# Two-block transformer with multi-head attention, routed tree projections, gated feed-forward

A Trainium2 kernel in raw Bass, and a series of changes to it. Each change is traced through the code, then its result is given.

The kernel runs as a row of phases, each a function with its own `Mem` buffers and an `nc.Block` in which each engine that the phase uses has its own program. `load_weights` loads and transposes weights and builds the relative-bias table; `project_heads` writes q and k to DRAM in three bf16 parts; `attend_heads` runs 64 head and batch groups over four rotating `qS` and `kS` buffers. `trees` does three rounds of a split-precision two-layer product, with hidden chunks in `psH` and outputs in `psO`, and `attend_wide` attends with the full width. No tile scheduler orders the engines: each producer raises a counting semaphore on the instruction that completes the data, and each consumer waits for a count worked out from the chunk index. The same counts, read the other way, keep a double-buffered slot from being overwritten before its readers are done.

## The inputs

The reference program's inputs, by name, type and shape:

~~~text
L0_attn_x: float32 [4, 1024, 128]
L0_attn_Wq: float32 [128, 128]
L0_attn_bq: float32 [128]
L0_attn_Wk: float32 [128, 128]
L0_attn_bk: float32 [128]
L0_attn_Wv: float32 [128, 128]
L0_attn_bv: float32 [128]
L0_attn_Wo: float32 [128, 128]
L0_attn_bo: float32 [128]
L0_attn_rel_emb: float32 [32, 16]
L0_ffn_q_node_w: float32 [15, 128]
L0_ffn_q_node_b: float32 [15]
L0_ffn_q_w1: float32 [16, 128, 64]
L0_ffn_q_b1: float32 [16, 64]
L0_ffn_q_w2: float32 [16, 64, 128]
L0_ffn_q_b2: float32 [16, 128]
L0_ffn_k_node_w: float32 [15, 128]
L0_ffn_k_node_b: float32 [15]
L0_ffn_k_w1: float32 [16, 128, 64]
L0_ffn_k_b1: float32 [16, 64]
L0_ffn_k_w2: float32 [16, 64, 128]
L0_ffn_k_b2: float32 [16, 128]
L0_ffn_v_node_w: float32 [15, 128]
L0_ffn_v_node_b: float32 [15]
L0_ffn_v_w1: float32 [16, 128, 64]
L0_ffn_v_b1: float32 [16, 64]
L0_ffn_v_w2: float32 [16, 64, 128]
L0_ffn_v_b2: float32 [16, 128]
L1_attn_Wq: float32 [128, 128]
L1_attn_Wk: float32 [128, 128]
L1_attn_Wv: float32 [128, 128]
L1_ffn_W_r: float32 [128, 128]
L1_ffn_W_k: float32 [128, 128]
L1_ffn_W_v: float32 [128, 128]
L1_ffn_mu_r: float32 [128]
L1_ffn_mu_k: float32 [128]
~~~

## The kernel

This version passes the check below. Parts that the changes do not touch are left out, as marked.

~~~python
from contextlib import ExitStack
import concourse.bass as bass
from concourse import mybir
ALU = mybir.AluOpType
ACT = mybir.ActivationFunctionType
AXX = mybir.AxisListType.X
F32, F32R = mybir.dt.float32, mybir.dt.float32r
BF16 = mybir.dt.bfloat16
P = 128
B = 4
T = 1024
D = 128
HEADS = 16
HD = D // HEADS
NT = B * T // P
TPB = T // P
CH = 512
TPC = CH // P
CPB = T // CH
NCH = B * T // CH
EPS = 1e-5
PARTS = 3
SROWS = PARTS * PARTS * HD
MROW = 96
HSZ = PARTS * HD * T
BUCKETS = 32
MAX_DIST = 128
NEAR = 2 * P
ERW = 3 * P
NEG = -1.0e30
HEAD_SCALE = HD ** -0.5
LEAVES = 16
NODES = 15
DEPTH = 4
LW = 64
FF = 3
HID = LEAVES * LW // P
SELROW = 64
VW = 32
class Mem:
    def __init__(self, nc, ctx, tag):
        self.nc, self.ctx, self.tag = nc, ctx, tag
    def sb(self, name, shape, dt=F32):
        return self.ctx.enter_context(self.nc.sbuf_tensor(f"{self.tag}_{name}", shape, dt))
    def ps(self, name, shape, dt=F32):
        return self.ctx.enter_context(self.nc.psum_tensor(f"{self.tag}_{name}", shape, dt))
    def sem(self, name):
        return self.nc.alloc_semaphore(name=f"{self.tag}_{name}")
class Steps:
    def __init__(self, eng, sem, base=0):
        self.eng, self.sem, self.base, self.n = eng, sem, base, 0
    def did(self, ins):
        self.n += 1
        return ins.then_inc(self.sem, 1)
    def settle(self):
        self.eng.wait_ge(self.sem, self.base + self.n)
    def settle_alone(self, passed):
        wait_alone(self.eng, self.sem, self.base + self.n, passed)
def wait_alone(eng, sem, value, passed):
    eng.wait_ge(sem, value)
    eng.sem_inc(passed, 1)
def load_weights(nc, m, g, ins):
# ... lines 63 to 72 left out
    psW = m.ps("psW", [P, 8, D])
    psN = m.ps("psN", [P, 512])
    psE = m.ps("psE", [P, 512])
    psF = [m.ps(f"psF{i}", [P, CH]) for i in range(2)]
    flipped, flip_taken = m.sem("flipped"), m.sem("flip_taken")
    loaded_x, loaded_w, loaded_misc = m.sem("loaded_x"), m.sem("loaded_w"), m.sem("loaded_misc")
    loaded_b2 = m.sem("loaded_b2")
    made, zeroed = m.sem("made"), m.sem("zeroed")
    transposed, bias_ready, erow_ready = m.sem("transposed"), m.sem("bias_ready"), m.sem("erow_ready")
    erow_stored, eb_loaded = m.sem("erow_stored"), m.sem("eb_loaded")
    copied, split = m.sem("copied"), m.sem("split")
    squares = ["L0_attn_Wq", "L0_attn_Wk", "L0_attn_Wv", "L0_attn_Wo", "L1_ffn_W_r", "L1_ffn_W_k", "L1_ffn_W_v"]
    def bcast(name, parts=P):
# ... lines 86 to 90 left out
    def column(name):
        return ins[name].rearrange("(d o) -> d o", o=1)
    W_N = len(squares) + FF
    with nc.Block() as block:
        @block.sync
        def _(sp):
            for i, name in enumerate(squares):
                sp.dma_start(wnat[:, i, :], ins[name]).then_inc(loaded_w, 16)
            for f, n in enumerate("qkv"):
                sp.dma_start(nodes_nat[f * NODES:(f + 1) * NODES, :], ins[f"L0_ffn_{n}_node_w"]).then_inc(loaded_w, 16)
            sp.dma_start(rel[:, :], ins["L0_attn_rel_emb"]).then_inc(loaded_misc, 16)
            sp.dma_start(onehot[:, :], ins["bucket_onehot"]).then_inc(loaded_misc, 16)
            x_t = ins["L0_attn_x"].rearrange("b (t p) d -> p (b t) d", p=P)
            for b in range(B):
                sp.dma_start(g["x"][:, b * TPB:(b + 1) * TPB, :], x_t[:, b * TPB:(b + 1) * TPB, :]).then_inc(loaded_x, 16)
            for i, name in enumerate(["L1_attn_Wq", "L1_attn_Wk", "L1_attn_Wv"]):
                sp.dma_start(g["w_c"][:, i, :], ins[name]).then_inc(loaded_x, 16)
            sp.wait_ge(loaded_w, 16 * W_N)
            sp.wait_ge(loaded_x, 16 * (B + 3))
            sp.wait_ge(erow_ready, 2)
            sp.dma_start(g["erow_dram"], erow[:, :]).then_inc(erow_stored, 16)
            sp.wait_ge(erow_stored, 16)
            sp.dma_start(ebrev[:, :, :], bass.AP(g["erow_dram"].tensor, 0, [[1, P], [ERW, HEADS], [1, NEAR]])).then_inc(eb_loaded, 16)
        @block.scalar
        def _(act):
            n = 0
            with nc.allow_non_contiguous_dma(reason="columns of biases, once"):
                for i, name in enumerate(["L0_attn_bq", "L0_attn_bk"]):
                    act.dma_start(g["bias_qk"][:, i:i + 1], column(name)).then_inc(loaded_misc, 16)
                for i, name in enumerate(["L1_ffn_mu_r", "L1_ffn_mu_k"]):
                    act.dma_start(g["mu"][:, i:i + 1], column(name)).then_inc(loaded_misc, 16)
                for f, nm in enumerate("qkv"):
                    act.dma_start(g["b1"][:, f, :], ins[f"L0_ffn_{nm}_b1"].rearrange("(m l) h -> (l h) m", l=2)).then_inc(loaded_misc, 16)
            act.dma_start(g["bv"][:, :], bcast("L0_attn_bv")).then_inc(loaded_misc, 16)
            act.dma_start(g["bo"][:, :], bcast("L0_attn_bo")).then_inc(loaded_misc, 16)
            for f, nm in enumerate("qkv"):
                act.dma_start(g["node_b"][:, f * NODES:(f + 1) * NODES], bcast(f"L0_ffn_{nm}_node_b")).then_inc(loaded_misc, 16)
                act.dma_start(g["w1"][:, f, :].rearrange("d (l h) -> d l h", l=LEAVES), ins[f"L0_ffn_{nm}_w1"].rearrange("l d h -> d l h")).then_inc(loaded_misc, 16)
                act.dma_start(g["w2"][:, f, :, :], ins[f"L0_ffn_{nm}_w2"].rearrange("(m l) h o -> (l h) m o", l=2)).then_inc(loaded_misc, 16)
            act.wait_ge(zeroed, 1)
            for f, nm in enumerate("qkv"):
                r = SELROW + f * LEAVES
                act.dma_start(b2f[r:r + LEAVES, f, :], ins[f"L0_ffn_{nm}_b2"]).then_inc(loaded_b2, 16)
            act.wait_ge(bias_ready, 1)
            act.activation(erow[:, :], psE[0:HEADS, 0:ERW], ACT.Exp, scale=HEAD_SCALE).then_inc(erow_ready, 1)
            act.wait_ge(transposed, 1)
            act.activation(g["w_a"][:, :, :], psW[:, 0:4, :], ACT.Copy).then_inc(copied, 1)
            act.activation(g["w_d"][:, :, :], psW[:, 4:7, :], ACT.Copy).then_inc(copied, 1)
            act.activation(g["node_wT"][:, :], psN[:, 0:FF * NODES], ACT.Copy).then_inc(copied, 1)
            act.wait_ge(copied, 3)
            for i in range(HEADS // 2):
                act.wait_ge(flipped, i + 1)
                act.activation(g["ebias"][:, 2 * i:2 * i + 2, :].rearrange("p h q -> p (h q)"), psF[i % 2][:, :], ACT.Copy).then_inc(flip_taken, 1)
            act.wait_ge(flip_taken, HEADS // 2)
            act.wait_ge(loaded_misc, 16 * (2 + 7 + 2 + 3 * FF))
        @block.gpsimd
        def _(pool):
            st = Steps(pool, made)
            st.did(pool.memset(identf[:, :], 0.0))
            st.did(pool.memset(g["identb"][:, :], 0.0))
            st.did(pool.memset(flip[:, :], 0.0))
# ... lines 152 to 174 left out
        def _(dve):
            dve.memset(b2f[:, :, :], 0.0).then_inc(zeroed, 1)
            st = Steps(dve, split)
            st.did(dve.memset(g["selT"][:, :], 0.0))
            dve.wait_ge(erow_ready, 1)
            dve.memset(erow[:, 0:P - 1], 0.0).then_inc(erow_ready, 1)
            dve.wait_ge(loaded_b2, 16 * FF)
            dve.wait_ge(zeroed, 1)
            for i in range(PARTS):
                src = b2f if i == 0 else b2d
                st.did(dve.tensor_copy(g["b2p"][:, i, :, :], src[:, :, :]))
                st.settle()
                if i < PARTS - 1:
                    st.did(dve.tensor_tensor(b2d[:, :, :], src[:, :, :], g["b2p"][:, i, :, :], ALU.subtract))
                    st.settle()
        @block.tensor
        def _(pe):
            pe.wait_ge(loaded_misc, 16 * (2 + 7 + 2 + 3 * FF))
            pe.matmul(psE[0:HEADS, 0:ERW], rel[:, :], onehot[:, :], start=True, stop=True).then_inc(bias_ready, 1)
            pe.wait_ge(made, 10)
            pe.wait_ge(loaded_w, 16 * W_N)
            for i in range(7):
                pe.transpose(psW[:, i, :], wnat[:, i, :], identf[:, :])
            pe.transpose(psN[:, 0:FF * NODES], nodes_nat[:, :], identf[0:FF * NODES, 0:FF * NODES]).then_inc(transposed, 1)
            pe.wait_ge(eb_loaded, 16)
            for i in range(HEADS // 2):
                if i >= 2:
                    pe.wait_ge(flip_taken, i - 1)
                pe.matmul(psF[i % 2][:, :], flip[:, :], ebrev[:, 2 * i:2 * i + 2, :].rearrange("p h q -> p (h q)"), start=True, stop=True).then_inc(flipped, 1)
def pipeline(eng, stages, count=NCH):
    most = max(lag for _, lag in stages)
    start = most + 2 + most % 2
# ... lines 207 to 220 left out
class Norm:
    STATS, SCALE = TPC + TPC, 4
# ... lines 223 to 239 left out
    def take_root(self, act, c, u):
        act.wait_ge(self.var_ready, c + 1)
        act.activation(self.root[:, u, :], self.var[:, u, :], ACT.Sqrt).then_inc(self.root_ready, 1)
    def scale(self, dve, c, u, transposed, early):
        st = Steps(dve, self.scale_steps, c * self.SCALE)
        r, t = self.newton[:, u, 0, :], self.newton[:, u, 1, :]
# ... lines 246 to 260 left out
def project_heads(nc, m, g, w, biased):
# ... lines 262 to 274 left out
    STORES = 2 * PARTS
    with nc.Block() as block:
        @block.vector
        def _(dve):
            def statistics(c, u, early):
                norm.statistics(dve, c, u)
            def scale(c, u, early):
                norm.scale(dve, c, u, transposed, early)
            def values(c, u, early):
                dve.wait_ge(qkv_done, c + 1)
                v_all = g["v_all"][:, :, :, :].rearrange("p h (c t) e -> p h c t e", t=TPC)
                for t in range(TPC):
                    vout = v_all[:, :, c, t, :]
                    vin = psV[u][:, t, :].rearrange("p (h e) -> p h e", h=HEADS)
                    if biased:
                        last = dve.tensor_tensor(vout, vin, g["bv"][:, :].rearrange("p (h e) -> p h e", h=HEADS), ALU.add)
                    else:
                        last = dve.tensor_copy(vout, vin)
                last.then_inc(v_taken, 1)
            def lows(c, u, early):
                dve.wait_ge(mid_ready, c + 1)
                dve.tensor_tensor(parts[u][:, :, 2, :], rest[:, u], parts[u][:, :, 1, :], ALU.subtract).then_inc(lo_ready, 1)
            pipeline(dve, [(scale, 1), (statistics, 0), (values, 3), (lows, 4)])
        @block.gpsimd
        def _(pool):
            def rests(c, u, early):
                wait_alone(pool, hi_ready, c + 1, passed)
                pool.tensor_tensor(rest[:, u], qk[:, u], parts[u][:, :, 0, :], ALU.subtract).then_inc(rest_ready, 1)
            pipeline(pool, [(rests, 3)])
        @block.scalar
        def _(act):
            def root(c, u, early):
                norm.take_root(act, c, u)
            def turned(c, u, early):
                act.wait_ge(transposed, c + 1)
                if not early:
                    act.wait_ge(qkv_done, c - 1)
                act.activation(xnT[:, u, :], psT[u][:, :], ACT.Copy).then_inc(xnT_ready, 1)
            def highs(c, u, early):
                act.wait_ge(qkv_done, c + 1)
                if not early:
                    act.wait_ge(rest_ready, c - 1)
                for i in range(2):
                    if biased:
                        ins = act.activation(qk[:, u, i, :], psQK[u][:, i, :], ACT.Identity, bias=g["bias_qk"][:, i:i + 1])
                    else:
                        ins = act.activation(qk[:, u, i, :], psQK[u][:, i, :], ACT.Copy, scale=HEAD_SCALE if i == 0 else 1.0)
                ins.then_inc(qk_ready, 1)
                act.wait_ge(qk_ready, c + 1)
                if not early:
                    act.wait_ge(stored[u], (c - u) * (8 * STORES))
                act.activation(parts[u][:, :, 0, :], qk[:, u], ACT.Copy).then_inc(hi_ready, 1)
            def mids(c, u, early):
                act.wait_ge(rest_ready, c + 1)
                act.activation(parts[u][:, :, 1, :], rest[:, u], ACT.Copy).then_inc(mid_ready, 1)
            pipeline(act, [(turned, 1), (root, 0), (highs, 3), (mids, 4)])
        @block.tensor
        def _(pe):
            def turn(c, u, early):
                pe.wait_ge(norm.xn_ready, c + 1)
                if not early:
                    pe.wait_ge(xnT_ready, c - 1)
                for t in range(TPC):
                    last = pe.transpose(psT[u][:, t * P:(t + 1) * P], norm.xn[:, u, t, :], g["identf"][:, :])
                last.then_inc(transposed, 1)
            def project(c, u, early):
                pe.wait_ge(xnT_ready, c + 1)
                if not early:
                    pe.wait_ge(qk_ready, c - 1)
                    pe.wait_ge(v_taken, c - 1)
                for i in range(2):
                    pe.matmul(psQK[u][:, i, :], w[:, i, :], xnT[:, u, :], start=True, stop=True)
                for t in range(TPC):
                    last = pe.matmul(psV[u][:, t, :], xnT[:, u, t * P:(t + 1) * P], w[:, 2, :], start=True, stop=True)
                last.then_inc(qkv_done, 1)
            pipeline(pe, [(turn, 1), (project, 2)])
        @block.sync
        def _(sp):
            def store(part, ready):
                def run(c, u, early):
                    sp.wait_ge(ready, c + 1)
                    at = (c - u) * (HSZ // 2) + u * CH
                    q = bass.AP(g["q_dram"].tensor, at + part * HD * T, [[B * HSZ, HEADS], [T, HD], [1, CH]])
                    sp.dma_start(q, parts[u][:, 0, part, :]).then_inc(stored[u], 16)
                    k = bass.AP(g["k_dram"].tensor, at + part * T, [[B * HSZ, HEADS], [PARTS * T, HD], [1, CH]])
                    sp.dma_start(k, parts[u][:, 1, part, :]).then_inc(stored[u], 16)
                return run
            pipeline(sp, [(store(0, hi_ready), 0), (store(1, mid_ready), 1), (store(2, lo_ready), 1)])
            for u in range(2):
                sp.wait_ge(stored[u], 16 * STORES * NCH // 2)
def attend_heads(nc, m, g, causal):
    SUMMED = TPB // 2
    ORDER = list(range(TPB)) if causal else [4, 5, 6, 0, 1, 2, 3, 7]
    def sums_before(k):
        return sum(qb < SUMMED for qb in ORDER[:k])
    NG = HEADS * B
    LAG = 3
    ROWS_AT = LAG
    halves = [[h for h in range(2) if (h + 1) * CH > kb * P] for kb in range(TPB)]
    first_unit = [sum(len(x) for x in halves[:kb]) for kb in range(TPB + 1)]
    UNITS = first_unit[-1]
    NS = 3
# ... lines 377 to 390 left out
    NMP = 2 if causal else 3
# ... lines 392 to 416 left out
    pv_done, o_taken = m.sem("pv_done"), m.sem("o_taken")
    def program(eng, step):
        for u in range(B):
            step(u, u, u)
        with eng.Fori(1, HEADS - 1) as h:
            for u in range(B):
                step(h * B + u, u, None)
        for u in range(B):
            step(NG - B + u, u, NG - B + u)
    with nc.Block() as block:
        @block.sync
        def _(sp):
            sp.wait_ge(cleared, 1)
            def load_s(n, u):
                q = bass.AP(g["q_dram"].tensor, n * HSZ, [[T, PARTS * HD], [0, PARTS], [1, T]])
                sp.dma_start(qS[u][0:SROWS, :], q).then_inc(s_loaded[u], 16)
                k = bass.AP(g["k_dram"].tensor, n * HSZ, [[0, PARTS], [T, HD * PARTS], [1, T]])
                sp.dma_start(kS[u][0:SROWS, :], k).then_inc(s_loaded[u], 16)
            def load_r(n, u):
                sp.wait_ge(rows_taken, n + 1)
                sp.dma_start(qS[u][MROW:MROW + NMP, :].rearrange("s (q w) -> s q w", w=P), mrow[u % 2][:, :]).then_inc(r_loaded[u], 16)
            for n in range(3):
                load_s(n, n)
            load_r(0, 0)
            def step(n, u, known):
                if known is None or known < NG - 3:
                    if known != 0:
                        sp.wait_ge(scores_done, n * UNITS)
                    load_s(n + 3, (u + 3) % B)
                if known is None or known < NG - 1:
                    load_r(n + 1, (u + 1) % B)
                if known != 0:
                    sp.wait_ge(o_taken, n)
                    sp.dma_start(store_at(n - 1), oT[(u + 1) % 2][:, :]).then_inc(o_stored[(u + 1) % 2], 16)
            def store_at(n):
                return bass.AP(g["o_dram"].tensor, n * (VW * T), [[2 * P, 4], [T, VW], [1, 2 * P]])
            program(sp, step)
            sp.wait_ge(o_taken, NG)
            sp.dma_start(store_at(NG - 1), oT[1][:, :]).then_inc(o_stored[1], 16)
            for p in range(2):
                sp.wait_ge(o_stored[p], 16 * NG // 2)
        @block.vector
        def _(dve):
            for u in range(B):
                dve.memset(qS[u][:, :].bitcast(F32), 0.0)
                last = dve.memset(kS[u][:, :], 1.0)
            last.then_inc(cleared, 1)
            def maxima(n, p, static):
                for k in range(TPB):
                    qb = ORDER[k]
                    dve.wait_ge(maxima_done, n * TPB + k + 1)
                    w = (qb + 1) * P if causal else T
                    if k == 0 and (static is None or static >= 2):
# ... lines 470 to 479 left out
                dve.wait_ge(nm_hi, n + 1)
                dve.scalar_tensor_tensor(nm[:, p, 1, :], mx[:, p, :], -1.0, nm[:, p, 0, :], ALU.mult, ALU.subtract).then_inc(nm_ready, 1)
            for n in range(2):
                maxima(n, n, n)
# ... lines 484 to 488 left out
        def _(pool):
# ... lines 490 to 502 left out
            def stage_v(n, p):
                src = g["v_all"][:, :, :, :].rearrange("p h (b t) e -> p (h b) t e", b=B)[:, n, :, :]
                ins = pool.tensor_copy(v_ones[p][:, :, 0:HD], src)
                if not causal:
                    ins = pool.tensor_copy(v_only[p][:, :, 0:HD], src)
                ins.then_inc(v_staged, 1)
            def minus_maxima(n, p, static):
                st = Steps(pool, nm_steps, n * 3)
# ... lines 511 to 518 left out
                st.settle_alone(passed)
                pool.tensor_tensor(nm[:, p, 2, :], nm_rest[:, p, :], nm[:, p, 1, :], ALU.subtract).then_inc(nm_ready, 1)
            def keep_later(n, p):
                pool.wait_ge(later_done, (n + 1) * SUMMED)
# ... lines 523 to 528 left out
            def step(n, u, known):
# ... lines 530 to 533 left out
                for kb in range(TPB):
                    a, z = near(kb)
                    wait_alone(pool, exp_done, n * UNITS + first_unit[kb + 1], passed)
                    if causal:
                        pool.tensor_tensor(probs[p][:, kb, a:z], probs[p][:, kb, a:z], ebias_of(n, u, z - a), ALU.mult).then_inc(near_done, 1)
                    else:
                        if kb == 0 and (known is None or known >= 2):
                            pool.wait_ge(pv_done, n - 1)
                        pool.tensor_tensor(masked[p][:, kb, 0:z - a], probs[p][:, kb, a:z], g["tri"][:, 0:z - a], ALU.mult).then_inc(near_done, 1)
                    if kb == 1 and not causal and more:
                        keep_later(n + 1, 1 - p)
# ... lines 545 to 552 left out
        def _(act):
# ... lines 554 to 585 left out
            def step(n, u, known):
                p = u % 2
                for kb in range(TPB):
                    for i, h in enumerate(halves[kb]):
# ... lines 590 to 592 left out
                        if kb == 0 and i == 0 and (known is None or known >= 2):
                            act.wait_ge(pv_done, n - 1)
                        act.activation(probs[p][:, kb, a:z], psS[unit % NS][:, a - h * CH:z - h * CH], ACT.Exp).then_inc(exp_done, 1)
                        if i > 0:
                            continue
# ... lines 598 to 608 left out
        def _(pe):
# ... lines 610 to 625 left out
            def max_rows(n, p, static):
                pe.wait_ge(nm_ready, n + 1)
                if static is None or static > 0:
                    pe.wait_ge(o_taken, n - 1)
                pe.matmul(psR, nm[:, p, :, :].rearrange("p s q -> p (s q)"), g["identb"][:, :], start=True, stop=True).then_inc(rows_done, 1)
            def scores(n, u, kb, static):
                if kb == 0:
# ... lines 633 to 643 left out
            def values(n, p, kb, static):
# ... lines 645 to 673 left out
                        pe.matmul(out.rearrange("p (q w) -> p q w", w=P), v_ones[p][:, kb, :], pr[:, c:TPB - c:TPB - 1 - 2 * c, :],
                                  start=kb == 0, stop=False, tile_position=(0, c * VW))
                    elif kb >= TPB - 1 - c:
                        pe.matmul(out[:, P:2 * P], ones_only[:, :], pr[:, TPB - 1 - c, :], start=False, stop=False, tile_position=(0, c * VW))
                    else:
                        pe.matmul(out[:, P:2 * P], v_ones[p][:, kb, :], pr[:, TPB - 1 - c, :], start=False, stop=False, tile_position=(0, c * VW))
                if kb < TPB - 1:
                    return
                for c in range(1, 4):
                    pe.matmul(psO[c * VW:(c + 1) * VW, 0:P], ones_only[:, :], probs[p][:, c, c * P:(c + 1) * P],
                              start=False, stop=False, tile_position=(0, c * VW))
                pe.wait_ge(near_done, (n + 1) * TPB)
                for half in range(2):
                    for c in range(4):
                        qb = TPB - 1 - c if half else c
                        last = pe.matmul(psO[c * VW:(c + 1) * VW, half * P:(half + 1) * P], v_only[p][:, qb, :], masked[p][:, qb, :],
                                         start=False, stop=half == 1, tile_position=(0, c * VW))
                last.then_inc(pv_done, 1)
            pe.wait_ge(cleared, 1)
            for n in range(2):
                for qb in range(TPB):
# ... lines 695 to 714 left out
class Gather:
# ... lines 716 to 734 left out
    def load(self, sp):
        g, o, r = self.g, self.g["o_dram"].tensor, self.g["r_dram"].tensor
        half = T // 2
        sp.dma_start(self.den[:, :], bass.AP(o, HD * T, [[VW * T, HEADS * B], [half, 2], [1, half]])).then_inc(self.den_loaded, 16)
        for b in range(2):
            self.load_num(sp, b)
        sp.wait_ge(self.rden_ready, 1)
        sp.dma_start(bass.AP(r, 0, [[half, P], [1, half]]), self.rden[:, :]).then_inc(self.rden_stored, 16)
        sp.wait_ge(self.rden_stored, 16)
        for b in range(B):
            if b >= 2:
                sp.wait_ge(self.att_ready, (b - 1) * CPB)
                self.load_num(sp, b)
            sp.dma_start(self.inv[b % 2][:, :], bass.AP(r, b * T, [[B * T, HEADS], [0, HD], [1, T]])).then_inc(self.loaded[b], 16)
    def load_num(self, sp, b):
        o = self.g["o_dram"].tensor
        sp.dma_start(self.num[b % 2][:, :], bass.AP(o, b * (VW * T), [[B * VW * T, HEADS], [T, HD], [1, T]])).then_inc(self.loaded[b], 16)
def add_projected(nc, m, g):
    norm, gather = Norm(m, g["x"]), Gather(nc, m, g)
    att = m.sb("att", [P, 2, TPC, P])
    xnT_now = m.sb("xnT_now", [P, 2, CH])
    NN = FF * NODES
# ... lines 757 to 769 left out
    ROUTE = 3 + DEPTH
    with nc.Block() as block:
        @block.sync
        def _(sp):
            gather.load(sp)
        @block.gpsimd
        def _(pool):
            def bias(c):
                xs = g["x"][:, c * TPC:(c + 1) * TPC, :]
                pool.tensor_tensor(xs, xs, g["bo"][:, :].unsqueeze(1).to_broadcast([P, TPC, D]), ALU.add).then_inc(bias_added, 1)
            def divide(c):
                b, u = c // CPB, c % CPB
                if u == 0:
                    pool.wait_ge(gather.loaded[b], 32)
                if c >= 2:
                    pool.wait_ge(projected, c - 1)
                gather.divide(pool, c, u, att)
            def low_part(c):
                pool.wait_ge(xnT_ready, 2 * c + 2)
                pool.tensor_tensor(g["x_lo"][:, c * CH:(c + 1) * CH], xnT_now[:, c % 2, :], g["x_hi"][:, c * CH:(c + 1) * CH].bitcast(F32),
                                   ALU.subtract).then_inc(lows_done, 1)
            AHEAD = 4
            for c in range(AHEAD):
                bias(c)
            for c in range(NCH):
                divide(c)
                if c + AHEAD < NCH:
                    bias(c + AHEAD)
                if c >= 3:
                    low_part(c - 3)
            for c in range(NCH - 3, NCH):
                low_part(c)
        @block.vector
        def _(dve):
            dve.memset(sel[:, :, :, :], 0.0).then_inc(cleared, 1)
            gather.reciprocals(dve)
            def add(c, u, early):
# ... lines 807 to 811 left out
                norm.statistics(dve, c, u)
            def scale(c, u, early):
                norm.scale(dve, c, u, transposed, early)
            def route(c, u, early):
# ... lines 816 to 840 left out
                assert st.n == ROUTE
                dve.tensor_scalar(sel[:, u, :, 0:FF * LEAVES], sel[:, u, :, SELROW:SELROW + FF * LEAVES], -1.0, None, ALU.add).then_inc(sel_ready, 1)
            pipeline(dve, [(scale, 2), (add, 1), (route, 3)])
        @block.scalar
        def _(act):
            def root(c, u, early):
                norm.take_root(act, c, u)
            def turned(c, u, early):
                act.wait_ge(transposed, c + 1)
                if not early:
                    act.wait_ge(noded, c - 1)
                    act.wait_ge(lows_done, c - 1)
                act.activation(xnT_now[:, u, :], psT[u][:, :], ACT.Copy).then_inc(xnT_ready, 1)
                act.activation(g["x_hi"][:, bass.ds(c * CH, CH)], psT[u][:, :], ACT.Copy).then_inc(xnT_ready, 1)
            def selected(c, u, early):
                act.wait_ge(sel_turned, c + 1)
                act.activation(g["selT"][:, bass.ds(c * CH, CH)], psL[:, :], ACT.Copy).then_inc(sel_taken, 1)
            pipeline(act, [(turned, 2), (root, 1), (selected, 4)])
        @block.tensor
# ... lines 860 to 889 left out
def trees(nc, m, g):
    NH = 4
    hid_hi = [m.sb(f"hid_hi{i}", [P, CH], F32R) for i in range(NH)]
    hid_lo = [m.sb(f"hid_lo{i}", [P, CH], F32R) for i in range(NH)]
    hid = [m.sb(f"hid{i}", [P, CH]) for i in range(2)]
    wp = [[[m.sb(f"w{k + 1}{part}{b}", [P, LEAVES * LW], F32R) for part in ("hi", "lo")] for k in range(2)] for b in range(2)]
    vT = m.sb("vT", [P, CH])
    psH = [m.ps(f"psH{i}", [P, CH]) for i in range(2)]
    psO = [m.ps(f"psO{i}", [P, CH]) for i in range(2)]
    psV = m.ps("psV", [P, CH])
    hidden_done, hid_ready, out_done, out_taken = m.sem("hidden_done"), m.sem("hid_ready"), m.sem("out_done"), m.sem("out_taken")
    lo_ready = m.sem("lo_ready")
    w_hi = [[m.sem(f"w_hi{f}{k}") for k in range(2)] for f in range(FF)]
    w_lo = [[m.sem(f"w_lo{f}{k}") for k in range(2)] for f in range(FF)]
    v_turned, v_taken = m.sem("v_turned"), m.sem("v_taken")
    used = m.sem("used")
    LAG = 2
    def split_weights(eng, f, k):
        src = g["w1"][:, f, :] if k == 0 else g["w2"][:, f, :, :].rearrange("p m o -> p (m o)")
        hi, lo = wp[f % 2][k]
        eng.tensor_copy(hi[:, :], src).then_inc(w_hi[f][k], 1)
        eng.wait_ge(w_hi[f][k], 1)
        eng.tensor_tensor(lo[:, :], src, hi[:, :].bitcast(F32), ALU.subtract).then_inc(w_lo[f][k], 1)
    with nc.Block() as block:
        def rounds(eng, body, start=None):
            for f in range(FF):
                if start:
                    start(f)
                if f == 0:
# ... lines 919 to 922 left out
                        body(f, b, u, False)
        @block.gpsimd
        def _(pool):
            split_weights(pool, 0, 1)
            for f in range(1, FF):
                if f >= 2:
                    pool.wait_ge(out_done, (f - 1) * NCH)
                for k in range(2):
                    split_weights(pool, f, k)
        @block.tensor
        def _(pe):
            def start(f):
                for k in range(2):
                    pe.wait_ge(w_lo[f][k], 1)
            def body(f, b, u, first):
                c = b * CPB + u + f * NCH
                toks = bass.ds(b * T + u * CH, CH)
                (w1_hi, w1_lo), (w2_hi, w2_lo) = wp[f % 2]
                for i in range(HID + LAG):
                    if i < HID:
                        n = c * HID + i
                        if not first or i >= 2:
                            pe.wait_ge(hid_ready, n - 1)
                        rows = slice(i * P, (i + 1) * P)
                        pe.matmul(psH[i % 2][:, :], w1_hi[:, rows], g["x_hi"][:, toks], start=True, stop=False)
                        pe.matmul(psH[i % 2][:, :], w1_hi[:, rows], g["x_lo"][:, toks], start=False, stop=False)
                        pe.matmul(psH[i % 2][:, :], w1_lo[:, rows], g["x_hi"][:, toks], start=False, stop=False)
                        a = (f * LEAVES + 2 * i) * LW
                        pe.matmul(psH[i % 2][:, :], g["leafx"][:, a:a + P], g["selT"][:, toks], start=False, stop=True).then_inc(hidden_done, 1)
                    if i >= LAG:
                        j = i - LAG
                        rows = slice(j * P, (j + 1) * P)
                        pe.wait_ge(hid_ready, c * HID + j + 1)
                        if j == 0 and not (first or (isinstance(b, int) and b == 0 and f == 0)):
                            pe.wait_ge(out_taken, c - 1)
                        pe.matmul(psO[u][:, :], w2_hi[:, rows], hid_hi[j % NH][:, :], start=j == 0, stop=False)
                        pe.matmul(psO[u][:, :], w2_lo[:, rows], hid_hi[j % NH][:, :], start=False, stop=False)
                        pe.wait_ge(lo_ready, c * HID + j + 1)
                        pe.matmul(psO[u][:, :], w2_hi[:, rows], hid_lo[j % NH][:, :], start=False, stop=False).then_inc(used, 1)
                for part in range(PARTS):
                    last = pe.matmul(psO[u][:, :], g["b2p"][:, part, f, :], g["selT"][:, toks], start=False, stop=part == PARTS - 1)
                last.then_inc(out_done, 1)
                if f == FF - 1:
                    pe.wait_ge(out_taken, c + 1)
                    pe.wait_ge(v_taken, b * CPB + u + 1)
                    for t in range(TPC):
                        last = pe.transpose(psV[:, t * P:(t + 1) * P], vT[:, t * P:(t + 1) * P], g["identf"][:, :])
                    last.then_inc(v_turned, 1)
            rounds(pe, body, start)
        @block.scalar
        def _(act):
            def body(f, b, u, first):
                c = b * CPB + u + f * NCH
                for i in range(HID):
                    n = c * HID + i
                    act.wait_ge(hidden_done, n + 1)
                    if not first or i >= 2:
                        act.wait_ge(lo_ready, n - 1)
                    if not first or i >= NH:
                        act.wait_ge(used, n - NH + 1)
                    act.activation(hid[i % 2][:, :], psH[i % 2][:, :], ACT.Relu, bias=g["b1"][:, f, i:i + 1])
                    act.activation(hid_hi[i % NH][:, :], psH[i % 2][:, :], ACT.Relu, bias=g["b1"][:, f, i:i + 1]).then_inc(hid_ready, 1)
            rounds(act, body)
        @block.vector
        def _(dve):
            dve.sem_inc(v_taken, 1)
            split_weights(dve, 0, 0)
            def body(f, b, u, first):
                c = b * CPB + u + f * NCH
                for i in range(HID):
                    n = c * HID + i
                    dve.wait_ge(hid_ready, n + 1)
                    if not first or i >= NH:
                        dve.wait_ge(used, n - NH + 1)
                    dve.tensor_tensor(hid_lo[i % NH][:, :], hid[i % 2][:, :], hid_hi[i % NH][:, :].bitcast(F32), ALU.subtract).then_inc(lo_ready, 1)
                outputs(f, b, u)
            def outputs(f, b, u):
                c = b * CPB + u + f * NCH
                dve.wait_ge(out_done, c + 1)
                if f < FF - 1:
                    dve.tensor_copy(g["qkT"][:, f, bass.ds(b * T + u * CH, CH)], psO[u][:, :]).then_inc(out_taken, 1)
                else:
                    dve.tensor_copy(vT[:, :], psO[u][:, :]).then_inc(out_taken, 1)
                    dve.wait_ge(v_turned, b * CPB + u + 1)
                    dve.tensor_copy(g["v_tok"][:, bass.ds(b * TPB + u * TPC, TPC), :], psV[:, :].rearrange("p (t d) -> p t d", t=TPC)).then_inc(v_taken, 1)
            rounds(dve, body)
def attend_wide(nc, m, g):
    SC = float(D) ** -0.5
# ... lines 1011 to 1019 left out
    flip_taken = [m.sem(f"flip_taken{h}") for h in range(2)]
    def batches(eng, body):
        body(0, True)
        with eng.Fori(1, B) as b:
            body(b, False)
    with nc.Block() as block:
        @block.tensor
        def _(pe):
            def score(b, qb, first):
                n = b * TPB + qb
                if qb == 0:
# ... lines 1031 to 1036 left out
                last.then_inc(scored, 1)
            def turn(b, qb, first):
                n = b * TPB + qb
                pe.wait_ge(exp_done, n + 1)
                for h in range(2):
# ... lines 1042 to 1046 left out
                    last.then_inc(flipped, 1)
            def value(b, qb, first):
                n = b * TPB + qb
                if not first or qb:
# ... lines 1051 to 1057 left out
                last.then_inc(valued, 1)
            def body(b, first):
                score(b, 0, first)
                score(b, 1, first)
# ... lines 1062 to 1068 left out
        def _(pool):
            def body(b, first):
                if not first:
                    pool.wait_ge(scored, b * TPB)
                pool.tensor_copy(qs[:, :], g["qkT"][:, 0, bass.ds(b * T, T)]).then_inc(q_staged, 1)
            batches(pool, body)
        @block.vector
        def _(dve):
            def body(b, first):
                def shift(qb):
                    n = b * TPB + qb
# ... lines 1080 to 1109 left out
        def _(act):
            def body(b, first):
                def exponentials(qb):
                    n = b * TPB + qb
                    p = qb % 2
                    act.wait_ge(shift_ready, n + 1)
                    if not first or qb >= 2:
                        act.wait_ge(flipped, 2 * n - 2)
                        act.wait_ge(rden_ready, n - 1)
                    act.activation(probs[p][:, :], psS[p][:, :], ACT.Exp, bias=nmx[:, p:p + 1], scale=SC,
                                   accum_out=den[:, p:p + 1]).then_inc(exp_done, 1)
                exponentials(0)
                for qb in range(TPB):
                    n = b * TPB + qb
                    act.wait_ge(flipped, 2 * n + 1)
                    if not first or qb >= 2:
                        act.wait_ge(valued, n - 1)
                    act.activation(turned[qb % 2][:, 0:CH], psT[:, 0, :], ACT.Copy).then_inc(flip_taken[0], 1)
                    if qb + 1 < TPB:
                        exponentials(qb + 1)
            batches(act, body)
# ... lines 1131 to 1155 left out
        def _(sp):
            gather.load(sp)
            for c in range(NCH):
                sp.wait_ge(out_ready, c + 1)
                dst = bass.AP(out.tensor, c * (CH * D), [[D, P], [P * D, TPC], [1, D]])
                sp.dma_start(dst, res[:, c % 2, :, :]).then_inc(out_stored[c % 2], 16)
            for u in range(2):
                sp.wait_ge(out_stored[u], 16 * NCH // 2)
        @block.gpsimd
        def _(pool):
            def divide(c, u):
                if u == 0:
                    pool.wait_ge(gather.loaded[c // CPB], 32)
                if c >= 2:
                    pool.wait_ge(att_turned, c - 1)
                gather.divide(pool, c, u, att)
            def squares(c, u):
                pool.wait_ge(relu_done, c + 1)
                if c >= 2:
                    pool.wait_ge(wide_done, c - 1)
                pool.tensor_tensor(kact[:, u, :], krelu[:, u, :], krelu[:, u, :], ALU.mult).then_inc(kact_ready, 1)
            def result(c, u):
                pool.wait_ge(gated_ready, c + 1)
                if c >= 2:
                    pool.wait_ge(out_stored[u], (c // 2) * 16)
                pool.tensor_tensor(res[:, u, :, :], gated[:, u, :].rearrange("p (t d) -> p t d", d=D), g["x"][:, c * TPC:(c + 1) * TPC, :],
                                   ALU.add).then_inc(out_ready, 1)
            for n in range(NCH + 5):
                if n < NCH:
                    divide(n, n % 2)
                if 0 <= n - 4 < NCH:
                    squares(n - 4, n % 2)
                if 0 <= n - 5 < NCH:
                    result(n - 5, (n - 5) % 2)
# ... lines 1190 to 1237 left out
        def _(act):
            def root(c, u, early):
                norm.take_root(act, c, u)
            def turned(c, u, early):
                act.wait_ge(transposed, c + 1)
                if not early:
                    act.wait_ge(mix_ready, c - 1)
                    act.wait_ge(edge_ready, c)
                act.activation(xT[u][:, 1:1 + CH], psT[u][:, :], ACT.Copy).then_inc(xT_ready, 1)
            def earlier(c, u, early):
                act.wait_ge(edge_ready, c + 1)
                if not early:
                    act.wait_ge(mix_ready, c - 1)
                for i in range(2):
                    last = act.activation(prev[:, u, i, :], xT[u][:, 0:CH], ACT.Copy, scale=omm[:, i:i + 1])
                last.then_inc(prev_ready, 1)
            def gates(c, u, early):
                act.wait_ge(keys_done, c + 1)
                if not early:
                    act.wait_ge(kact_ready, c - 1)
                act.activation(krelu[:, u, :], psK[:, :], ACT.Relu).then_inc(relu_done, 1)
                act.wait_ge(gates_done, c + 1)
                if not early:
                    act.wait_ge(gated_ready, c - 1)
                act.activation(gate[:, u, :], psR[u][:, :], ACT.Sigmoid).then_inc(gate_ready, 1)
            pipeline(act, [(earlier, 3), (gates, 4), (turned, 2), (root, 1)])
# ... lines 1264 to 1301 left out
def build(nc, ins, out, phases=99):
    ctx = ExitStack()
    with ctx:
        gm = Mem(nc, ctx, "g")
        g = {
# ... lines 1307 to 1314 left out
            "q_dram": nc.dram_tensor("q_parts", [HEADS, B, PARTS, HD, T], BF16, kind="Internal").ap(),
            "k_dram": nc.dram_tensor("k_parts", [HEADS, B, HD, PARTS, T], BF16, kind="Internal").ap(),
            "o_dram": nc.dram_tensor("head_outputs", [HEADS, B, VW, T], F32, kind="Internal").ap(),
            "r_dram": nc.dram_tensor("reciprocals", [HEADS, B, T], F32, kind="Internal").ap(),
            "erow_dram": nc.dram_tensor("bias_rows", [HEADS, ERW], F32, kind="Internal").ap(),
# ... lines 1320 to 1361 left out
_INS = ['L0_attn_x', 'L0_attn_Wq', 'L0_attn_bq', 'L0_attn_Wk', 'L0_attn_bk', 'L0_attn_Wv', 'L0_attn_bv', 'L0_attn_Wo',
# ... lines 1363 to 1367 left out
def kernel(**inputs):
# ... lines 1369 to 1374 left out
    for name in [*_INS, "bucket_onehot"]:
        a = bucket_onehot() if name == "bucket_onehot" else _np.ascontiguousarray(inputs[name])
        arrays[f"in_{name}"] = a
        ins[name] = nc.dram_tensor(f"in_{name}", a.shape, _mybir.dt.from_np(a.dtype), kind="ExternalInput").ap()
    out = nc.dram_tensor("out_x", (B, T, D), F32, kind="ExternalOutput").ap()
# ... lines 1380 to 1383 left out
~~~

## The check

Each version is built for the chip and then run in the instruction-level simulator with its race detector on. The run must end, and the outputs must be finite and agree with the reference within bounds. A version can fail by a data race (a PSUM bank conflict among them), a semaphore race, a deadlock, NaN or inf, wrong values, a read of memory that it has not written, or a refusal by the build. The simulator fills memory that was never written with NaN and refuses most reads of bytes that still belong to an earlier tile.

## Change 1, to the kernel above

~~~diff
--- before.py
+++ after.py
@@ -899,17 +899,17 @@
     psV = m.ps("psV", [P, CH])
     hidden_done, hid_ready, out_done, out_taken = m.sem("hidden_done"), m.sem("hid_ready"), m.sem("out_done"), m.sem("out_taken")
     lo_ready = m.sem("lo_ready")
-    w_hi = [[m.sem(f"w_hi{f}{k}") for k in range(2)] for f in range(FF)]
-    w_lo = [[m.sem(f"w_lo{f}{k}") for k in range(2)] for f in range(FF)]
+    w_hi = [m.sem(f"w_hi{k}") for k in range(2)]
+    w_lo = [m.sem(f"w_lo{k}") for k in range(2)]
     v_turned, v_taken = m.sem("v_turned"), m.sem("v_taken")
     used = m.sem("used")
     LAG = 2
     def split_weights(eng, f, k):
         src = g["w1"][:, f, :] if k == 0 else g["w2"][:, f, :, :].rearrange("p m o -> p (m o)")
         hi, lo = wp[f % 2][k]
-        eng.tensor_copy(hi[:, :], src).then_inc(w_hi[f][k], 1)
-        eng.wait_ge(w_hi[f][k], 1)
-        eng.tensor_tensor(lo[:, :], src, hi[:, :].bitcast(F32), ALU.subtract).then_inc(w_lo[f][k], 1)
+        eng.tensor_copy(hi[:, :], src).then_inc(w_hi[k], 1)
+        eng.wait_ge(w_hi[k], f + 1)
+        eng.tensor_tensor(lo[:, :], src, hi[:, :].bitcast(F32), ALU.subtract).then_inc(w_lo[k], 1)
     with nc.Block() as block:
         def rounds(eng, body, start=None):
             for f in range(FF):
@@ -933,7 +933,7 @@
         def _(pe):
             def start(f):
                 for k in range(2):
-                    pe.wait_ge(w_lo[f][k], 1)
+                    pe.wait_ge(w_lo[k], f + 1)
             def body(f, b, u, first):
                 c = b * CPB + u + f * NCH
                 toks = bass.ds(b * T + u * CH, CH)
~~~

The change replaces the per-round semaphores `w_hi[f][k]` and `w_lo[f][k]` in `trees` with one counting semaphore per `k`, waited on at `f + 1`. Two things are to be checked: whether the vector engine's wait for `w_hi[0]` at 1 can be met only by its own `tensor_copy`, and whether `w_lo[k]` reaching `f + 1` means that round `f`'s `lo` in `wp[f % 2][k]` is written.

`split_weights` copies into `hi` and raises `w_hi[k]`, waits for `w_hi[k]` at `f + 1`, then subtracts into `lo` and raises `w_lo[k]`. For k = 0 the vector engine runs round 0 by `split_weights(dve, 0, 0)`, and Pool runs rounds 1 and 2. Ahead of Pool's round 1 copy stand only `split_weights(pool, 0, 1)`, which uses index 1, and `if f >= 2:`, which is not taken.

So no line orders Pool's increment of `w_hi[0]` against the vector engine's wait at 1. Pool's copy into `wp[1][0]` can meet that wait while the vector copy into `wp[0][0]` is still running. The Trainium skill's page "VectorE: DVE Perf Modes" says a same-engine read-after-write needs its semaphore, so the subtraction can read a stale `hi`.

`w_lo[0]` has the same fault: Pool's round 1 subtraction can meet `start(0)` at 1. Pool raises `w_hi[0]` before `w_lo[0]`, so the first semaphore is where the race is met.

Verdict: it fails with a semaphore race.

Result: the version failed with a semaphore race.

~~~text
SemaphoreRace: Pool (I-4777) increments semaphore 105:trees_w_hi0 from 1 to 2 and is not ordered after DVE (I-6221)'s wait for it >= 1, which can be met by DVE (I-6219) (incremented it to 1) and also by this update: on hardware the wait may pass after either.
~~~

## Change 2, to the kernel above

This one passes the check and is taken as given; a later change starts from it.

~~~diff
--- before.py
+++ after.py
@@ -894,10 +894,11 @@
     hid = [m.sb(f"hid{i}", [P, CH]) for i in range(2)]
     wp = [[[m.sb(f"w{k + 1}{part}{b}", [P, LEAVES * LW], F32R) for part in ("hi", "lo")] for k in range(2)] for b in range(2)]
     vT = m.sb("vT", [P, CH])
-    psH = [m.ps(f"psH{i}", [P, CH]) for i in range(2)]
+    NP = 4
+    psH = [m.ps(f"psH{i}", [P, CH]) for i in range(NP)]
     psO = [m.ps(f"psO{i}", [P, CH]) for i in range(2)]
     psV = m.ps("psV", [P, CH])
-    hidden_done, hid_ready, out_done, out_taken = m.sem("hidden_done"), m.sem("hid_ready"), m.sem("out_done"), m.sem("out_taken")
+    hidden_done, hid_ready, out_taken = m.sem("hidden_done"), m.sem("hid_ready"), m.sem("out_taken")
     lo_ready = m.sem("lo_ready")
     w_hi = [[m.sem(f"w_hi{f}{k}") for k in range(2)] for f in range(FF)]
     w_lo = [[m.sem(f"w_lo{f}{k}") for k in range(2)] for f in range(FF)]
@@ -926,7 +927,7 @@
             split_weights(pool, 0, 1)
             for f in range(1, FF):
                 if f >= 2:
-                    pool.wait_ge(out_done, (f - 1) * NCH)
+                    pool.wait_ge(used, (f - 1) * NCH * HID)
                 for k in range(2):
                     split_weights(pool, f, k)
         @block.tensor
@@ -941,14 +942,17 @@
                 for i in range(HID + LAG):
                     if i < HID:
                         n = c * HID + i
-                        if not first or i >= 2:
-                            pe.wait_ge(hid_ready, n - 1)
+                        if not first or i >= NP:
+                            pe.wait_ge(hid_ready, n - NP + 1)
                         rows = slice(i * P, (i + 1) * P)
-                        pe.matmul(psH[i % 2][:, :], w1_hi[:, rows], g["x_hi"][:, toks], start=True, stop=False)
-                        pe.matmul(psH[i % 2][:, :], w1_hi[:, rows], g["x_lo"][:, toks], start=False, stop=False)
-                        pe.matmul(psH[i % 2][:, :], w1_lo[:, rows], g["x_hi"][:, toks], start=False, stop=False)
+                        pe.matmul(psH[i % NP][:, :], w1_hi[:, rows], g["x_hi"][:, toks], start=True, stop=False)
+                        pe.matmul(psH[i % NP][:, :], w1_hi[:, rows], g["x_lo"][:, toks], start=False, stop=False)
+                        pe.matmul(psH[i % NP][:, :], w1_lo[:, rows], g["x_hi"][:, toks], start=False, stop=False)
                         a = (f * LEAVES + 2 * i) * LW
-                        pe.matmul(psH[i % 2][:, :], g["leafx"][:, a:a + P], g["selT"][:, toks], start=False, stop=True).then_inc(hidden_done, 1)
+                        pe.matmul(psH[i % NP][:, :], g["leafx"][:, a:a + P], g["selT"][:, toks], start=False, stop=True).then_inc(hidden_done, 1)
+                    if i == HID:
+                        for part in range(PARTS):
+                            pe.matmul(psO[u][:, :], g["b2p"][:, part, f, :], g["selT"][:, toks], start=False, stop=False)
                     if i >= LAG:
                         j = i - LAG
                         rows = slice(j * P, (j + 1) * P)
@@ -958,10 +962,7 @@
                         pe.matmul(psO[u][:, :], w2_hi[:, rows], hid_hi[j % NH][:, :], start=j == 0, stop=False)
                         pe.matmul(psO[u][:, :], w2_lo[:, rows], hid_hi[j % NH][:, :], start=False, stop=False)
                         pe.wait_ge(lo_ready, c * HID + j + 1)
-                        pe.matmul(psO[u][:, :], w2_hi[:, rows], hid_lo[j % NH][:, :], start=False, stop=False).then_inc(used, 1)
-                for part in range(PARTS):
-                    last = pe.matmul(psO[u][:, :], g["b2p"][:, part, f, :], g["selT"][:, toks], start=False, stop=part == PARTS - 1)
-                last.then_inc(out_done, 1)
+                        pe.matmul(psO[u][:, :], w2_hi[:, rows], hid_lo[j % NH][:, :], start=False, stop=j == HID - 1).then_inc(used, 1)
                 if f == FF - 1:
                     pe.wait_ge(out_taken, c + 1)
                     pe.wait_ge(v_taken, b * CPB + u + 1)
@@ -980,8 +981,8 @@
                         act.wait_ge(lo_ready, n - 1)
                     if not first or i >= NH:
                         act.wait_ge(used, n - NH + 1)
-                    act.activation(hid[i % 2][:, :], psH[i % 2][:, :], ACT.Relu, bias=g["b1"][:, f, i:i + 1])
-                    act.activation(hid_hi[i % NH][:, :], psH[i % 2][:, :], ACT.Relu, bias=g["b1"][:, f, i:i + 1]).then_inc(hid_ready, 1)
+                    act.activation(hid[i % 2][:, :], psH[i % NP][:, :], ACT.Relu, bias=g["b1"][:, f, i:i + 1])
+                    act.activation(hid_hi[i % NH][:, :], psH[i % NP][:, :], ACT.Relu, bias=g["b1"][:, f, i:i + 1]).then_inc(hid_ready, 1)
             rounds(act, body)
         @block.vector
         def _(dve):
@@ -998,7 +999,7 @@
                 outputs(f, b, u)
             def outputs(f, b, u):
                 c = b * CPB + u + f * NCH
-                dve.wait_ge(out_done, c + 1)
+                dve.wait_ge(used, (c + 1) * HID)
                 if f < FF - 1:
                     dve.tensor_copy(g["qkT"][:, f, bass.ds(b * T + u * CH, CH)], psO[u][:, :]).then_inc(out_taken, 1)
                 else:
~~~

## Change 3, on top of change 2

This one passes the check and is taken as given; later changes start from it.

~~~diff
--- before.py
+++ after.py
@@ -76,7 +76,7 @@
     psF = [m.ps(f"psF{i}", [P, CH]) for i in range(2)]
     flipped, flip_taken = m.sem("flipped"), m.sem("flip_taken")
     loaded_x, loaded_w, loaded_misc = m.sem("loaded_x"), m.sem("loaded_w"), m.sem("loaded_misc")
-    loaded_b2 = m.sem("loaded_b2")
+    loaded_b2, loaded_rel = m.sem("loaded_b2"), m.sem("loaded_rel")
     made, zeroed = m.sem("made"), m.sem("zeroed")
     transposed, bias_ready, erow_ready = m.sem("transposed"), m.sem("bias_ready"), m.sem("erow_ready")
     erow_stored, eb_loaded = m.sem("erow_stored"), m.sem("eb_loaded")
@@ -94,26 +94,27 @@
     with nc.Block() as block:
         @block.sync
         def _(sp):
+            sp.dma_start(rel[:, :], ins["L0_attn_rel_emb"]).then_inc(loaded_rel, 16)
+            sp.dma_start(onehot[:, :], ins["bucket_onehot"]).then_inc(loaded_rel, 16)
             for i, name in enumerate(squares):
                 sp.dma_start(wnat[:, i, :], ins[name]).then_inc(loaded_w, 16)
             for f, n in enumerate("qkv"):
                 sp.dma_start(nodes_nat[f * NODES:(f + 1) * NODES, :], ins[f"L0_ffn_{n}_node_w"]).then_inc(loaded_w, 16)
-            sp.dma_start(rel[:, :], ins["L0_attn_rel_emb"]).then_inc(loaded_misc, 16)
-            sp.dma_start(onehot[:, :], ins["bucket_onehot"]).then_inc(loaded_misc, 16)
+            sp.wait_ge(erow_ready, 2)
+            sp.dma_start(g["erow_dram"], erow[:, :]).then_inc(erow_stored, 16)
             x_t = ins["L0_attn_x"].rearrange("b (t p) d -> p (b t) d", p=P)
             for b in range(B):
                 sp.dma_start(g["x"][:, b * TPB:(b + 1) * TPB, :], x_t[:, b * TPB:(b + 1) * TPB, :]).then_inc(loaded_x, 16)
             for i, name in enumerate(["L1_attn_Wq", "L1_attn_Wk", "L1_attn_Wv"]):
                 sp.dma_start(g["w_c"][:, i, :], ins[name]).then_inc(loaded_x, 16)
+            sp.wait_ge(erow_stored, 16)
+            sp.dma_start(ebrev[:, :, :], bass.AP(g["erow_dram"].tensor, 0, [[1, P], [ERW, HEADS], [1, NEAR]])).then_inc(eb_loaded, 16)
             sp.wait_ge(loaded_w, 16 * W_N)
             sp.wait_ge(loaded_x, 16 * (B + 3))
-            sp.wait_ge(erow_ready, 2)
-            sp.dma_start(g["erow_dram"], erow[:, :]).then_inc(erow_stored, 16)
-            sp.wait_ge(erow_stored, 16)
-            sp.dma_start(ebrev[:, :, :], bass.AP(g["erow_dram"].tensor, 0, [[1, P], [ERW, HEADS], [1, NEAR]])).then_inc(eb_loaded, 16)
         @block.scalar
         def _(act):
-            n = 0
+            act.wait_ge(bias_ready, 1)
+            act.activation(erow[:, :], psE[0:HEADS, 0:ERW], ACT.Exp, scale=HEAD_SCALE).then_inc(erow_ready, 1)
             with nc.allow_non_contiguous_dma(reason="columns of biases, once"):
                 for i, name in enumerate(["L0_attn_bq", "L0_attn_bk"]):
                     act.dma_start(g["bias_qk"][:, i:i + 1], column(name)).then_inc(loaded_misc, 16)
@@ -131,8 +132,6 @@
             for f, nm in enumerate("qkv"):
                 r = SELROW + f * LEAVES
                 act.dma_start(b2f[r:r + LEAVES, f, :], ins[f"L0_ffn_{nm}_b2"]).then_inc(loaded_b2, 16)
-            act.wait_ge(bias_ready, 1)
-            act.activation(erow[:, :], psE[0:HEADS, 0:ERW], ACT.Exp, scale=HEAD_SCALE).then_inc(erow_ready, 1)
             act.wait_ge(transposed, 1)
             act.activation(g["w_a"][:, :, :], psW[:, 0:4, :], ACT.Copy).then_inc(copied, 1)
             act.activation(g["w_d"][:, :, :], psW[:, 4:7, :], ACT.Copy).then_inc(copied, 1)
@@ -142,7 +141,7 @@
                 act.wait_ge(flipped, i + 1)
                 act.activation(g["ebias"][:, 2 * i:2 * i + 2, :].rearrange("p h q -> p (h q)"), psF[i % 2][:, :], ACT.Copy).then_inc(flip_taken, 1)
             act.wait_ge(flip_taken, HEADS // 2)
-            act.wait_ge(loaded_misc, 16 * (2 + 7 + 2 + 3 * FF))
+            act.wait_ge(loaded_misc, 16 * (7 + 2 + 3 * FF))
         @block.gpsimd
         def _(pool):
             st = Steps(pool, made)
@@ -189,7 +188,7 @@
                     st.settle()
         @block.tensor
         def _(pe):
-            pe.wait_ge(loaded_misc, 16 * (2 + 7 + 2 + 3 * FF))
+            pe.wait_ge(loaded_rel, 32)
             pe.matmul(psE[0:HEADS, 0:ERW], rel[:, :], onehot[:, :], start=True, stop=True).then_inc(bias_ready, 1)
             pe.wait_ge(made, 10)
             pe.wait_ge(loaded_w, 16 * W_N)
@@ -364,7 +363,7 @@
                 sp.wait_ge(stored[u], 16 * STORES * NCH // 2)
 def attend_heads(nc, m, g, causal):
     SUMMED = TPB // 2
-    ORDER = list(range(TPB)) if causal else [4, 5, 6, 0, 1, 2, 3, 7]
+    ORDER = list(range(TPB)) if causal else [4, 5, 6, 3, 0, 1, 2, 7]
     def sums_before(k):
         return sum(qb < SUMMED for qb in ORDER[:k])
     NG = HEADS * B
@@ -426,7 +425,6 @@
     with nc.Block() as block:
         @block.sync
         def _(sp):
-            sp.wait_ge(cleared, 1)
             def load_s(n, u):
                 q = bass.AP(g["q_dram"].tensor, n * HSZ, [[T, PARTS * HD], [0, PARTS], [1, T]])
                 sp.dma_start(qS[u][0:SROWS, :], q).then_inc(s_loaded[u], 16)
@@ -436,7 +434,9 @@
                 sp.wait_ge(rows_taken, n + 1)
                 sp.dma_start(qS[u][MROW:MROW + NMP, :].rearrange("s (q w) -> s q w", w=P), mrow[u % 2][:, :]).then_inc(r_loaded[u], 16)
             for n in range(3):
+                sp.wait_ge(cleared, n + 1)
                 load_s(n, n)
+            sp.wait_ge(cleared, B)
             load_r(0, 0)
             def step(n, u, known):
                 if known is None or known < NG - 3:
@@ -459,8 +459,7 @@
         def _(dve):
             for u in range(B):
                 dve.memset(qS[u][:, :].bitcast(F32), 0.0)
-                last = dve.memset(kS[u][:, :], 1.0)
-            last.then_inc(cleared, 1)
+                dve.memset(kS[u][:, :], 1.0).then_inc(cleared, 1)
             def maxima(n, p, static):
                 for k in range(TPB):
                     qb = ORDER[k]
@@ -677,11 +676,10 @@
                         pe.matmul(out[:, P:2 * P], ones_only[:, :], pr[:, TPB - 1 - c, :], start=False, stop=False, tile_position=(0, c * VW))
                     else:
                         pe.matmul(out[:, P:2 * P], v_ones[p][:, kb, :], pr[:, TPB - 1 - c, :], start=False, stop=False, tile_position=(0, c * VW))
+                    if 0 < c == kb:
+                        pe.matmul(out[:, 0:P], ones_only[:, :], pr[:, c, :], start=False, stop=False, tile_position=(0, c * VW))
                 if kb < TPB - 1:
                     return
-                for c in range(1, 4):
-                    pe.matmul(psO[c * VW:(c + 1) * VW, 0:P], ones_only[:, :], probs[p][:, c, c * P:(c + 1) * P],
-                              start=False, stop=False, tile_position=(0, c * VW))
                 pe.wait_ge(near_done, (n + 1) * TPB)
                 for half in range(2):
                     for c in range(4):
~~~

## Change 4, on top of change 3

~~~diff
--- before.py
+++ after.py
@@ -76,7 +76,7 @@
     psF = [m.ps(f"psF{i}", [P, CH]) for i in range(2)]
     flipped, flip_taken = m.sem("flipped"), m.sem("flip_taken")
     loaded_x, loaded_w, loaded_misc = m.sem("loaded_x"), m.sem("loaded_w"), m.sem("loaded_misc")
-    loaded_b2, loaded_rel = m.sem("loaded_b2"), m.sem("loaded_rel")
+    loaded_b2 = m.sem("loaded_b2")
     made, zeroed = m.sem("made"), m.sem("zeroed")
     transposed, bias_ready, erow_ready = m.sem("transposed"), m.sem("bias_ready"), m.sem("erow_ready")
     erow_stored, eb_loaded = m.sem("erow_stored"), m.sem("eb_loaded")
@@ -94,27 +94,26 @@
     with nc.Block() as block:
         @block.sync
         def _(sp):
-            sp.dma_start(rel[:, :], ins["L0_attn_rel_emb"]).then_inc(loaded_rel, 16)
-            sp.dma_start(onehot[:, :], ins["bucket_onehot"]).then_inc(loaded_rel, 16)
             for i, name in enumerate(squares):
                 sp.dma_start(wnat[:, i, :], ins[name]).then_inc(loaded_w, 16)
             for f, n in enumerate("qkv"):
                 sp.dma_start(nodes_nat[f * NODES:(f + 1) * NODES, :], ins[f"L0_ffn_{n}_node_w"]).then_inc(loaded_w, 16)
-            sp.wait_ge(erow_ready, 2)
-            sp.dma_start(g["erow_dram"], erow[:, :]).then_inc(erow_stored, 16)
+            sp.dma_start(rel[:, :], ins["L0_attn_rel_emb"]).then_inc(loaded_misc, 16)
+            sp.dma_start(onehot[:, :], ins["bucket_onehot"]).then_inc(loaded_misc, 16)
             x_t = ins["L0_attn_x"].rearrange("b (t p) d -> p (b t) d", p=P)
             for b in range(B):
                 sp.dma_start(g["x"][:, b * TPB:(b + 1) * TPB, :], x_t[:, b * TPB:(b + 1) * TPB, :]).then_inc(loaded_x, 16)
             for i, name in enumerate(["L1_attn_Wq", "L1_attn_Wk", "L1_attn_Wv"]):
                 sp.dma_start(g["w_c"][:, i, :], ins[name]).then_inc(loaded_x, 16)
+            sp.wait_ge(loaded_w, 16 * W_N)
+            sp.wait_ge(loaded_x, 16 * (B + 3))
+            sp.wait_ge(erow_ready, 2)
+            sp.dma_start(g["erow_dram"], erow[:, :]).then_inc(erow_stored, 16)
             sp.wait_ge(erow_stored, 16)
             sp.dma_start(ebrev[:, :, :], bass.AP(g["erow_dram"].tensor, 0, [[1, P], [ERW, HEADS], [1, NEAR]])).then_inc(eb_loaded, 16)
-            sp.wait_ge(loaded_w, 16 * W_N)
-            sp.wait_ge(loaded_x, 16 * (B + 3))
         @block.scalar
         def _(act):
-            act.wait_ge(bias_ready, 1)
-            act.activation(erow[:, :], psE[0:HEADS, 0:ERW], ACT.Exp, scale=HEAD_SCALE).then_inc(erow_ready, 1)
+            n = 0
             with nc.allow_non_contiguous_dma(reason="columns of biases, once"):
                 for i, name in enumerate(["L0_attn_bq", "L0_attn_bk"]):
                     act.dma_start(g["bias_qk"][:, i:i + 1], column(name)).then_inc(loaded_misc, 16)
@@ -132,6 +131,8 @@
             for f, nm in enumerate("qkv"):
                 r = SELROW + f * LEAVES
                 act.dma_start(b2f[r:r + LEAVES, f, :], ins[f"L0_ffn_{nm}_b2"]).then_inc(loaded_b2, 16)
+            act.wait_ge(bias_ready, 1)
+            act.activation(erow[:, :], psE[0:HEADS, 0:ERW], ACT.Exp, scale=HEAD_SCALE).then_inc(erow_ready, 1)
             act.wait_ge(transposed, 1)
             act.activation(g["w_a"][:, :, :], psW[:, 0:4, :], ACT.Copy).then_inc(copied, 1)
             act.activation(g["w_d"][:, :, :], psW[:, 4:7, :], ACT.Copy).then_inc(copied, 1)
@@ -141,7 +142,7 @@
                 act.wait_ge(flipped, i + 1)
                 act.activation(g["ebias"][:, 2 * i:2 * i + 2, :].rearrange("p h q -> p (h q)"), psF[i % 2][:, :], ACT.Copy).then_inc(flip_taken, 1)
             act.wait_ge(flip_taken, HEADS // 2)
-            act.wait_ge(loaded_misc, 16 * (7 + 2 + 3 * FF))
+            act.wait_ge(loaded_misc, 16 * (2 + 7 + 2 + 3 * FF))
         @block.gpsimd
         def _(pool):
             st = Steps(pool, made)
@@ -188,7 +189,7 @@
                     st.settle()
         @block.tensor
         def _(pe):
-            pe.wait_ge(loaded_rel, 32)
+            pe.wait_ge(loaded_misc, 16 * (2 + 7 + 2 + 3 * FF))
             pe.matmul(psE[0:HEADS, 0:ERW], rel[:, :], onehot[:, :], start=True, stop=True).then_inc(bias_ready, 1)
             pe.wait_ge(made, 10)
             pe.wait_ge(loaded_w, 16 * W_N)
~~~

The change puts the `rel` and `onehot` loads back on `loaded_misc` and moves the `erow` activation, its store and the `ebrev` load later in their queues. Two things are to be checked: whether `loaded_misc` reaches its full awaited count without any load standing behind a wait on `bias_ready`, and whether `erow` is complete before its store and `erow_dram` is stored before `ebrev` is loaded.

The awaited count `16 * (2 + 7 + 2 + 3 * FF)` is 320, twenty loads of 16. Sync issues two of them, `rel` and `onehot`, ahead of its first wait. The scalar queue issues seven for `bias_qk`, `mu` and `b1`, two for `bv` and `bo`, and three per f, eighteen in all. Those eighteen stand ahead of `act.wait_ge(zeroed, 1)` and `act.wait_ge(bias_ready, 1)`. The count therefore fills without the tensor engine, whose matmul into `psE` then raises `bias_ready`.

`erow` has two writers. The activation raises `erow_ready` to 1; the vector engine waits for 1, and its memset of `erow[:, 0:P - 1]` raises it to 2. Sync waits for 2 before the store. Its waits just before, for 160 on `loaded_w` and 112 on `loaded_x`, are filled by its own ten and seven loads, already issued. The store adds 16 to `erow_stored`, and sync waits for all 16 before the `ebrev` load. The Trainium skill's page "DMA: Bandwidth & Descriptors" says the full increment means the data has landed.

Verdict: it passes the check.

Result: the version passed the check.

## Change 5, on top of change 3

~~~diff
--- before.py
+++ after.py
@@ -425,6 +425,7 @@
     with nc.Block() as block:
         @block.sync
         def _(sp):
+            sp.wait_ge(cleared, 1)
             def load_s(n, u):
                 q = bass.AP(g["q_dram"].tensor, n * HSZ, [[T, PARTS * HD], [0, PARTS], [1, T]])
                 sp.dma_start(qS[u][0:SROWS, :], q).then_inc(s_loaded[u], 16)
@@ -434,9 +435,7 @@
                 sp.wait_ge(rows_taken, n + 1)
                 sp.dma_start(qS[u][MROW:MROW + NMP, :].rearrange("s (q w) -> s q w", w=P), mrow[u % 2][:, :]).then_inc(r_loaded[u], 16)
             for n in range(3):
-                sp.wait_ge(cleared, n + 1)
                 load_s(n, n)
-            sp.wait_ge(cleared, B)
             load_r(0, 0)
             def step(n, u, known):
                 if known is None or known < NG - 3:
@@ -459,7 +458,8 @@
         def _(dve):
             for u in range(B):
                 dve.memset(qS[u][:, :].bitcast(F32), 0.0)
-                dve.memset(kS[u][:, :], 1.0).then_inc(cleared, 1)
+                last = dve.memset(kS[u][:, :], 1.0)
+            last.then_inc(cleared, 1)
             def maxima(n, p, static):
                 for k in range(TPB):
                     qb = ORDER[k]
~~~

The change makes `cleared` rise once, after the last `kS` memset, and has the sync engine wait for it once before all loads. Two things are to be checked: whether that single increment orders every `qS` and `kS` memset before the loads that overwrite those buffers, and whether every remaining wait on `cleared` asks for no more than 1 and still protects what follows it.

The loop over u issues eight memsets on the vector engine, `qS[u]` then `kS[u]` for u from 0 to 3, and they are the first instructions of its program, with no wait ahead of them. `last` ends as the memset of `kS[3]`, the eighth, and `last.then_inc(cleared, 1)` rides on it. The vector queue is strict FIFO, so that increment comes after the other seven memsets. On sync, `sp.wait_ge(cleared, 1)` precedes the three `load_s(n, n)`, `load_r(0, 0)` and every load in `step`, the first into buffer 3 included. All four buffers are thus cleared before any load writes into one.

The waits on `cleared` in the printed code are now two, sync's and `pe.wait_ge(cleared, 1)`. The waits for `n + 1` and for `B` are gone, so one increment meets both that remain. The tensor engine's wait stands ahead of its first loop, and a count of 1 now covers all eight memsets, so its matmuls find the zero rows of `qS` and the one rows of `kS` in place.

Verdict: it passes the check.

Result: the version passed the check.
